# A change to a kernel

A Trainium2 kernel in raw Bass. Each change is traced through the code before it is run; then its result is given, and at the end why.

## The inputs

From the reference program:

~~~python
kernel_name = 'mk_flamingo_gated_d2_seqx_r4_414dc5'
~~~

The reference program's inputs, by name, type and shape:

~~~text
x: float32 [8, 112, 256]
ctx_768: float32 [8, 375, 192]
g_xattn: float32 [2]
g_ffn: float32 [2]
L0_xattn_Wq: float32 [256, 256]
L0_xattn_bq: float32 [256]
L0_xattn_Wk: float32 [192, 256]
L0_xattn_bk: float32 [256]
L0_xattn_Wv: float32 [192, 256]
L0_xattn_bv: float32 [256]
L0_xattn_Wo: float32 [256, 256]
L0_xattn_bo: float32 [256]
L0_ffn_ln_gamma: float32 [256]
L0_ffn_ln_beta: float32 [256]
L0_ffn_abel_w: float32 [256, 256]
L0_ffn_abel_b: float32 [256]
L0_ffn_moe_gate_w: float32 [256, 8]
L0_ffn_moe_gate_b: float32 [8]
L0_ffn_ew1: float32 [8, 256, 512]
L0_ffn_eb1: float32 [8, 512]
L0_ffn_ew2: float32 [8, 512, 256]
L0_ffn_eb2: float32 [8, 256]
L0_ffn_gens: float32 [3, 256, 256]
L0_ffn_gc_w: float32 [512, 1]
L0_ffn_gc_b: float32 [1]
L1_xattn_Wq: float32 [256, 1024]
L1_xattn_Wk: float32 [192, 1024]
L1_xattn_Wv: float32 [192, 1024]
L1_xattn_Wo: float32 [1024, 256]
L1_xattn_bo: float32 [256]
L1_xattn_q_down: float32 [256, 32]
L1_xattn_q_up: float32 [32, 1024]
L1_xattn_q_alpha: float32 [1]
L1_xattn_k_down: float32 [192, 32]
L1_xattn_k_up: float32 [32, 1024]
L1_xattn_k_alpha: float32 [1]
L1_xattn_v_down: float32 [192, 32]
L1_xattn_v_up: float32 [32, 1024]
L1_xattn_v_alpha: float32 [1]
L1_xattn_o_down: float32 [1024, 32]
L1_xattn_o_up: float32 [32, 256]
L1_xattn_o_alpha: float32 [1]
L1_xattn_Wk_ipa: float32 [192, 1024]
L1_xattn_Wv_ipa: float32 [192, 1024]
L1_ffn_Wg_s: float32 [512, 256]
L1_ffn_Wu_s: float32 [512, 256]
L1_ffn_Wd_s: float32 [256, 512]
L1_ffn_Wg: float32 [8, 512, 256]
L1_ffn_Wu: float32 [8, 512, 256]
L1_ffn_Wd: float32 [8, 256, 512]
L1_ffn_Wr: float32 [8, 256]
L1_ffn_rb: float32 [8]
~~~

## The kernel

This version passes the check below. Parts that the changes do not touch are left out, as marked.

~~~python
from contextlib import ExitStack
import concourse.bass as bass
from concourse import mybir
F32 = mybir.dt.float32
F16 = mybir.dt.float16
U32 = mybir.dt.uint32
ALU = mybir.AluOpType
ACT = mybir.ActivationFunctionType
AX = mybir.AxisListType
B, S, C = 8, 112, 256
KV, CKV = 375, 192
H = 16
# ... lines 13 to 15 left out
T = B * S
HT = T // 2
E = 8
FF = 512
NM = FF // 128
WS = 64.0
CLAMP = 10000.0
EPS = 1e-5
IPA = 4
ORG = KV - IPA
RANK = 32
HS = 16.0
OS = 16.0
NP = H // 2
SQ, DEG = 2, 8
# ... lines 31 to 39 left out
STAGE_N = 3072
# ... lines 41 to 45 left out
SLOTS = 128
NT = (2 * T - E) // SLOTS + E
STEPS = B + NT
PIECE = 512
PIECES = 6
PIECES0 = 4
CUTS0 = E * PIECES0
# ... lines 53 to 58 stand in the diff
        self.width = H * dim
        self.tiles = self.width // 128
# ... lines 61 to 97 left out
def build(nc, a, out):
    ctx = ExitStack()
    with ctx:
        def sb(name, shape, dt=F32):
            return ctx.enter_context(nc.sbuf_tensor(name, shape, dt))
        def sem(name):
            return ctx.enter_context(nc.semaphore(name))
        X = sb("X", [S, B, C])
        Y = sb("Y", [S, B, C])
# ... lines 107 to 110 left out
        ST = sb("ST", [128, 2, STAGE_N])
        W0 = sb("W0", [128, 2, PA0_N], F16)
# ... lines 113 to 128 left out
        qflat = qz[:, :, :, :, :].rearrange("p a q h n -> p (a q h n)")
# ... lines 130 to 135 left out
        sums = sb("sums", [S, 2, H])
        rinv = sb("rinv", [S, H])
        tg = sb("tg", [S, 4])
        tgs = sb("tgs", [S, 4])
# ... lines 140 to 145 left out
        m8 = sb("m8", [S, B, 8])
        i8 = sb("i8", [S, B, 8], U32)
        i8f = sb("i8f", [S, B, 8])
        w12 = sb("w12", [S, 4, B])
# ... lines 150 to 159 left out
        SP2 = ctx.enter_context(nc.psum_tensor("sp", [128, 2, 512], F32))
# ... lines 161 to 163 left out
        SB_, TB_, OBK, GB = pb[0:2], pb[2:4], pb[4:6], pb[6:8]
        w1_dram = nc.dram_tensor("w1_scratch", [128, 2, 8 * 1024], F16).ap()
# ... lines 166 to 172 stand in the diff
        VF = V[:, :, :, :, :].rearrange("p a b c d -> p (a b c d)")
        AB = VF[0:S, 7168:7168 + 2 * B * C].bitcast(F32).rearrange("p (b c) -> p b c", b=B)
        junk = qflat[0:S, 7168 - 4 * C:7168].bitcast(F32).rearrange("p (b c) -> p b c", b=2)
        def factors(home):
# ... lines 177 to 180 left out
        ZF = ZA[:, :, :].rearrange("p b c -> p (b c)")
        cut_in = ZF[:, 0:2 * PIECE].rearrange("p (a n) -> p a n", a=2)
        cut_out = ZF[:, 2 * PIECE:4 * PIECE].bitcast(F16).rearrange("p (a q n) -> p a q n", a=2, q=2)
        zeros = W1[:, 0, 0:2 * C].bitcast(F32)
        W1F = W1[:, :, :].rearrange("p q n -> p (q n)")
        cF = cT[:, :, :, :].rearrange("p q k n -> p (q k n)")
        BLK = E * PIECE
# ... lines 188 to 190 left out
        for home, q, c, n in EARLY + LATE:
# ... lines 192 to 195 left out
        for home, q, c, n in HOMES0:
# ... lines 197 to 203 left out
        ys = ST1[:, 2304:2304 + 2 * C].rearrange("p (a n) -> p a n", a=2)
        high0, high1 = ST[:, 0, 1536:3072], ST[:, 1, 1536:3072]
        hf0 = high0[:, 0:2 * FF].rearrange("p (a n) -> p a n", a=2)
        ys0 = high0[:, 2 * FF:2 * FF + 2 * C].rearrange("p (a n) -> p a n", a=2)
# ... lines 208 to 211 left out
        old0 = [W0[:, q, 0:1024] for q in range(2)]
        merge_at = [ZF[:, 0:1024], WKV0[:, :, :].rearrange("p a n -> p (a n)").bitcast(F32)]
        spare = ZF[:, 1024:2048].bitcast(F16)
        merge_cut = [[spare[:, 0:1024], spare[:, 1024:2048]], old0]
# ... lines 216 to 222 stand in the diff
        below16 = rs(0, S // 2).bitcast(F16)
        all16 = rs(56, S // 2).bitcast(F16)
        earlier = rs(112, E * E).rearrange("p (e f) -> p e f", e=E)
# ... lines 226 to 229 left out
        used, base, upto = rs(340, E), rs(348, E), rs(356, E)
# ... lines 231 to 234 left out
        slot, slot_u = rs(708, 16), rs(724, 16).bitcast(U32)
        share = rs(740, 2 * B).rearrange("p (j b) -> p j b", j=2)
# ... lines 237 to 242 stand in the diff
            return W0[:, q, o + k * n:o + (k + 1) * n]
        def row(name, q):
            o, n = ROW[name]
            return RW[0:1, q, o:o + n]
        def bc(ap, shape):
            return ap.broadcast_to(shape)
        names = """x_in small_in ident_set ones_col const_set ones_set below_set eyes_set
# ... lines 250 to 261 stand in the diff
                s_mm1 mx_done1 exp_done1 t_mm1 hi_done1 lo_done1 pv_mm1 g_mm1 g_hi1 g_free1 r_done1 o_rd1
                ipa_patch1 ipa_sc1 ipa_z1 ipa_m1 ipa_e1 ipa_s1 ipa_r1 ipa_pn1 vi_in0 vi_in1
                rt_mm_0 rt_lg_0 rt_m8_0 rt_i8_0 rt_sm_0 rt_act_0 f_mm_0 f_act_0 f_dve_0
                rt_mm_1 rt_lg_1 rt_m8_1 rt_i8_1 rt_sm_1""".split():
# ... lines 266 to 283 left out
        for k in range(2):
            for g in range(2):
                c0, c1 = g * 4 * KV, (g + 1) * 4 * KV
# ... lines 287 to 291 left out
        LORA_CHUNKS = len(lora_parts)
        chunks1 = []
        for j, (c0, w, dst) in enumerate(lora_parts):
            rows = slice(2 * RANK, 3 * RANK) if j < 2 else slice(RANK, 2 * RANK)
            chunks1.append((3 * RANK, w, a["lora"][:, c0:c0 + w], dst, [(rows, 0, w, dst[rows, :])], []))
        def context_cut(dst, j):
            hi = dst[:, 0, j * 2048:(j + 1) * 2048]
            return hi, [(slice(0, 128), 0, 1024, dst[:, 1, j * 2048:j * 2048 + 1024]),
                        (slice(K2, 128), 1024, 1024, hi[K2:128, 1024:2048])]
        for j, name in enumerate(("ki", "vi")):
            chunks1.append((128, 2048, a["w1" + name], *context_cut(WI1, j), []))
        chunks = chunks0 + chunks1
# ... lines 304 to 310 stand in the diff
            for n in range(first, last):
                if F0 + 2 <= n < F0 + LORA_CHUNKS:
                    sp.wait_ge(s["chunk_lo"], n - 1)
                elif n >= STAGES:
# ... lines 315 to 318 left out
        NAMES = "qkvo"
        def factor_pairs(p):
            name, c0 = NAMES[p // 4], p % 4 * 512
# ... lines 322 to 356 left out
        def merge_lo(dve, h):
            dve.wait_ge(s["merge_hi"], h + 1)
            hi, lo = merge_cut[h % 2]
            rows = slice(0, 128)
# ... lines 361 to 386 left out
        def cut_hi(act, n):
            rows, cols, src, hi, lo, lora = chunks[n]
            chunk_arrived(act, n)
            act.activation(hi, staged(n, 0, cols), ACT.Copy,
                           scale=WS if n not in plain else 1.0).then_inc(s["chunk_hi"], 1)
# ... lines 392 to 394 left out
        def cut_lo(dve, n, j):
            part, c0, w, dst = lo_pieces(n)[j]
            if j == 0:
                dve.wait_ge(s["chunk_hi"], n + 1)
            x = dve.scalar_tensor_tensor(dst, staged(n, c0, w)[part], WS if n not in plain else 1.0,
                                         chunks[n][3][part, c0:c0 + w], ALU.mult, ALU.subtract)
            if j == len(lo_pieces(n)) - 1:
                x.then_inc(s["chunk_lo"], 1)
# ... lines 403 to 443 left out
        def turn_tensor(pe, r, src, ready):
            for n, (k, g) in enumerate(GROUPS):
                i = 4 * r + n
                if k == 0:
                    pe.wait_ge(*ready[g])
                if i >= 2:
                    pe.wait_ge(s["ln_tlo"], i - 1)
                for j in range(4):
                    mm = pe.transpose(turn_bank(r, i)[:, j * S:(j + 1) * S], src[:, 4 * g + j, k * 128:(k + 1) * 128],
                                      identf[0:S, 0:S])
                mm.then_inc(s["ln_tmm"], 1)
# ... lines 455 to 474 left out
        def counts(L):
            F, U = len(L.front), len(L.front) + len(L.out)
# ... lines 477 to 508 left out
        def front_done(L, bv, bs, which):
            F, U, _, _ = counts(L)
# ... lines 511 to 906 left out
                pool.tensor_scalar(whole, whole, WS, None, ALU.mult).then_inc(s["cut_up"], 1)
# ... lines 908 to 911 left out
                pool.tensor_copy(hi, whole).then_inc(s["cut_hi"], 1)
            else:
                pool.wait_ge(s["cut_hi"], n + 1)
                pool.tensor_tensor(lo, whole, hi, ALU.subtract).then_inc(s["cut_lo"], 1)
# ... lines 916 to 1040 left out
        def router_tensor(pe, l, turned):
            name, bias = ("gate", "gate_b") if l == 0 else ("router1", "rb")
            pe.wait_ge(s["ln_tlo"], turned)
            for b in range(B):
                dst = pb[4][0:S, b * E:(b + 1) * E]
# ... lines 1046 to 1053 left out
        def router_scalar(act, l):
# ... lines 1055 to 1057 left out
            else:
                act.wait_ge(s["rt_mm_1"], 1)
                act.activation(lg[:, :, :], pb[4][0:S, 0:B * E].rearrange("p (b e) -> p b e", b=B), ACT.Sigmoid,
                               scale=1.0 / WS).then_inc(s["rt_lg_1"], 1)
# ... lines 1062 to 1080 left out
        GATE, UP, XB, HB2, YB = pb[0:2], pb[2:4], pb[4], pb[5], pb[6:8]
        def rows(t):
# ... lines 1083 to 1087 left out
        def ranks_gpsimd(pool):
            pool.memset(all16, 1.0).then_inc(s["rank_set"], 1)
            pool.memset(oh16[:, 16, :], 0.0).then_inc(s["rank_set"], 1)
            pool.iota(full, [[SLOTS, 7]], base=0, channel_multiplier=0, allow_small_or_imprecise_dtypes=True)\
                .then_inc(s["rank_set"], 1)
            pool.iota(number, [[1, NT]], base=0, channel_multiplier=0, allow_small_or_imprecise_dtypes=True)\
                .then_inc(s["rank_set"], 1)
            pool.iota(expert, [[0, 1]], base=0, channel_multiplier=1, allow_small_or_imprecise_dtypes=True)\
# ... lines 1096 to 1101 stand in the diff
        def earlier_vector(dve):
            dve.wait_ge(s["ident_set"], 6)
            dve.tensor_tensor(earlier, bc(iota8[:, :].unsqueeze(2), [S, E, E]), bc(iota8[:, :].unsqueeze(1), [S, E, E]),
                              ALU.is_gt).then_inc(s["rank_cleared"], 1)
# ... lines 1106 to 1112 stand in the diff
            else:
                dve.tensor_scalar(tgs[:, 3:4], tg[:, 3:4], 1.0 / (WS * HS), None, ALU.mult)\
                   .then_inc(s["rank_cleared"], 1)
# ... lines 1116 to 1127 left out
            if l == 0:
                dve.tensor_tensor(w12[:, 2, :], m8[:, :, 0], m8[:, :, 1], ALU.subtract).then_inc(sm, 1)
                dve.wait_ge(s["rt_act_0"], 1)
                dve.tensor_scalar(w12[:, 1, :], w12[:, 0, :], -1.0, 1.0, ALU.mult, ALU.add).then_inc(sm, 1)
# ... lines 1132 to 1138 stand in the diff
            dve.tensor_tensor(several[:, :, 0:7], bc(counts_.unsqueeze(2), [S, E, 7]),
                              bc(full.unsqueeze(1), [S, E, 7]), ALU.is_gt).then_inc(done, 1)
            dve.wait_ge(done, d0 + 1)
# ... lines 1142 to 1157 left out
            dve.tensor_copy(slot_u, slot).then_inc(s["slot_set"], 1)
# ... lines 1159 to 1165 left out
            dve.tensor_scalar(owner_i, owner, float(E - 1), None, ALU.min).then_inc(s["owner_set"], 1)
            if l == 0:
                dve.tensor_scalar(owner, owner, float(E - 1), None, ALU.min).then_inc(s["sel_set"], 1)
# ... lines 1169 to 1172 left out
                dve.wait_ge(s["sel_set"], 2)
                dve.tensor_scalar(sel[:, :, :], sel[:, :, :], expert, None, ALU.is_equal).then_inc(s["sel_set"], 1)
                dve.tensor_scalar(sel16, owner[0:E, :], expert[0:E], HS, ALU.is_equal, ALU.mult)\
# ... lines 1176 to 1188 stand in the diff
            pe.wait_ge(s["bias_set"], 1)
            pe.wait_ge(s["sel_set"], 4)
            pe.matmul(pb[1][:, 0:NM * NT], b1T[:, :], sel[:, :, :].rearrange("p m i -> p (m i)"), start=True, stop=True)\
              .then_inc(s["bias_mm"], 1)
        def bias_vector(dve):
            dve.wait_ge(s["bias_mm"], 1)
            dve.tensor_copy(b1T[:, :], pb[0][0:E * NM, 0:128]).then_inc(s["bias_set"], 1)
            dve.wait_ge(s["bias_mm"], 2)
            dve.tensor_copy(tile_bias, pb[1][:, 0:NM * NT]).then_inc(s["bias_set"], 1)
        def tiles0_tensor(pe):
            owner_of = {}
            def turn_x(i):
                pe.wait_ge(s["xs_in"][i % 3], 16 * (i // 3 + 1))
                if i >= 1:
                    pe.wait_ge(s["x_lo"], i)
                for k in range(2):
                    mm = pe.transpose(XB[:, k * SLOTS:(k + 1) * SLOTS], xs0[:, i % 3, k * 128:(k + 1) * 128],
                                      identf[:, :])
                mm.then_inc(s["x_mm"], 1)
            def up(i):
# ... lines 1209 to 1225 left out
            def down(i):
# ... lines 1227 to 1229 left out
                dst = YB[i % 2][:, 0:C]
# ... lines 1231 to 1261 left out
        def cut_x0_vector(dve, i):
            dve.wait_ge(s["x_hi"], i + 1)
            dve.scalar_tensor_tensor(xsT0[:, i % 3, 1, :, :], XB[:, 0:C].rearrange("p (k n) -> p k n", k=2), 1.0,
                                     xsT0[:, i % 3, 0, :, :], ALU.mult, ALU.subtract).then_inc(s["x_lo"], 1)
# ... lines 1266 to 1282 stand in the diff
                    act.wait_ge(s["up_mm0"], i + 1)
                    if i >= 2:
                        act.wait_ge(s["h_lo"], i - 1)
                    for m in range(NM):
                        x = act.activation(hf0[:, i % 2, m * SLOTS:(m + 1) * SLOTS],
# ... lines 1288 to 1297 stand in the diff
        def tiles0_vector(dve):
            for i in range(2):
                cut_x0_vector(dve, i)
            for i in range(NT + 1):
                if i + 2 < NT:
                    cut_x0_vector(dve, i + 2)
                if i < NT:
# ... lines 1305 to 1308 left out
                    dve.tensor_scalar(hi, hf0[:, i % 2, :], HS, None, ALU.mult).then_inc(s["h_hi"], 1)
                    dve.wait_ge(s["h_hi"], i + 1)
                    dve.scalar_tensor_tensor(hTs0[:, i % 2, 1, :, :].rearrange("p k n -> p (k n)"), hf0[:, i % 2, :],
                                             HS, hi, ALU.mult, ALU.subtract).then_inc(s["h_lo"], 1)
                expm_vector(dve, units_beside(i))
                for p in PRODUCTS[i]:
# ... lines 1315 to 1357 stand in the diff
                    rows_in(3)
# ... lines 1359 to 1364 left out
        def tiles_tensor(pe):
# ... lines 1366 to 1391 left out
            def turn_h(t):
# ... lines 1393 to 1395 left out
                for m in range(NM):
                    mm = pe.transpose(HB2[:, m * SLOTS:m * SLOTS + rows(t)], hfs[0:rows(t), t % 2, m * 128:(m + 1) * 128],
                                      identf[0:rows(t), 0:rows(t)])
                mm.then_inc(s["h_mm"], 1)
            def turn_x(t):
                i = t - B
                pe.wait_ge(s["xs_in"][i % 3], 16 * (NT // 3 + i // 3 + 1))
                if i >= 1:
                    pe.wait_ge(s["x_lo"], NT + i)
                for k in range(2):
                    mm = pe.transpose(XB[:, k * SLOTS:(k + 1) * SLOTS], xs[:, i % 3, k * 128:(k + 1) * 128], identf[:, :])
                mm.then_inc(s["x_mm"], 1)
            def down(t):
                pe.wait_ge(s["h_lo"], NT + t + 1)
                if t >= 2:
                    pe.wait_ge(s["y_rd"], NT + t - 1)
                i = 0
                for k in range(NM):
                    for qa, qb in PARTS:
                        mm = pe.matmul(YB[t % 2][0:rows(t), 0:C], hTs[:, t % 2, qa, k, 0:rows(t)],
# ... lines 1416 to 1418 left out
            for t in range(STEPS + 2):
                if t < STEPS:
                    up(t)
                if t == 0:
# ... lines 1423 to 1428 stand in the diff
                    down(t - 2)
                for u in rows_ahead(t)[1:]:
                    turn_x(u)
        def tiles_scalar(act):
# ... lines 1433 to 1439 left out
            def cut_x(t):
                i = t - B
                act.wait_ge(s["x_mm"], NT + i + 1)
                if i >= 2:
                    act.wait_ge(s["up_mm2"], t - 1)
                act.activation(xsT[:, t % 2, 0, :, :], XB[:, 0:C].rearrange("p (k n) -> p k n", k=2), ACT.Copy)\
                   .then_inc(s["x_hi"], 1)
# ... lines 1447 to 1460 stand in the diff
                        act.wait_ge(s["h_f"], t - 1)
                    act.activation(sgs[0:rows(t), t % 2, :], GATE[t % 2][0:rows(t), :], ACT.Silu, scale=1.0 / WS)\
                       .then_inc(s["gate_act"], 1)
                if 1 <= t <= STEPS:
# ... lines 1465 to 1474 stand in the diff
                    dve.wait_ge(s["gate_act"], t + 1)
                    dve.wait_ge(s["up_mm2"], t + 1)
# ... lines 1477 to 1487 left out
                for u in rows_ahead(t):
                    dve.wait_ge(s["x_hi"], NT + u - B + 1)
                    dve.scalar_tensor_tensor(xsT[:, u % 2, 1, :, :], XB[:, 0:C].rearrange("p (k n) -> p k n", k=2), 1.0,
                                             xsT[:, u % 2, 0, :, :], ALU.mult, ALU.subtract).then_inc(s["x_lo"], 1)
                if 2 <= t < B + 2:
                    u = t - 2
# ... lines 1494 to 1524 stand in the diff
                    dst = home[:, 0:n * BLK].rearrange("p (c m) -> p c m", c=n)[:, :, e * PIECE:(e + 1) * PIECE]
                    sp.dma_start(dst, cut_dram[e + 1, :, q, c:c + n, :]).then_inc(s["routed_in"][1], 16)
        def tiles_sync(sp):
            sp.dma_start(SW, cut_dram[0, :, :, :, :]).then_inc(s["shared_in"][0], 16)
            weights_sync(sp, LATE)
            sp.wait_ge(s["scattered"], 16 * 4 * B)
            for i in range(NT):
# ... lines 1532 to 1540 stand in the diff
        for _ in range(SQ):
            EU += [("turn", g, 0) for g in range(3)] + [("square", g, 0) for g in range(3)]
        EU += [("turn", 0, 0), ("turn", 1, 0), ("pair", 1, 0), ("pair", 0, 0)]
        KEPT = [n for n, (kind, g, t) in enumerate(EU) if kind == "square" or (kind == "horner" and t == 1)]
        HORNER = 3 * (DEG - 1)
# ... lines 1546 to 1550 left out
        def expm_tensor(pe, units):
            for n in units:
                kind, g, t = EU[n]
                bank = exp_bank(n)
                if n == 0:
                    pe.wait_ge(s["e_lo"], 4)
                    pe.wait_ge(s["eyes_set"], 1)
                if kind == "pair":
                    pe.wait_ge(s["e_lo"], 4 + n)
                elif HORNER <= n < HORNER + 3:
                    pe.wait_ge(s["e_lo"], 4 + HORNER)
                elif n >= 2:
                    pe.wait_ge(s["e_lo"], 4 + n - (1 if n < HORNER else 2))
                if kind == "turn":
                    last = [i for i, k in enumerate(KEPT) if k < n and EU[k][1] == g][-1]
                    pe.wait_ge(s["e_f"], 6 + last + 1)
                    for c in range(2):
                        for m in range(2):
                            mm = pe.transpose(bank[:, c * 256 + m * 128:c * 256 + (m + 1) * 128],
                                              RF[:, g, m, c * 128:(c + 1) * 128], identf[:, :])
                else:
                    left = BT if kind == "horner" else RT
                    right = 2 if kind == "pair" else g
                    for m in range(2):
                        i = 0
                        for k in range(2):
                            if kind == "horner" and k == 1:
                                c0 = m * 256 + m * 128
                                pe.matmul(bank[:, c0:c0 + 128], eyes[:, 0, :], eyes[:, t - 1, :],
                                          start=False, stop=False)
                            for qa, qb in PARTS:
                                mm = pe.matmul(bank[:, m * 256:(m + 1) * 256], left[:, qa, g, k, m * 128:(m + 1) * 128],
                                               R16[:, qb, right, k, :], start=(i == 0), stop=(i == 5))
                                i += 1
                mm.then_inc(s["e_mm"], 1)
        GT = VF[:, 7168:7168 + 3072].bitcast(F32).rearrange("p (g n) -> p g n", g=3)
        def expm_first_scalar(act):
            act.wait_ge(s["e_in"], 32)
            act.activation(BT[:, 0, :, :, :].rearrange("p g k n -> p g (k n)"), GT, ACT.Copy,
                           scale=WS / 2 ** SQ).then_inc(s["e_hi"], 1)
# ... lines 1591 to 1625 left out
        def expm_vector(dve, units):
            for n in units:
# ... lines 1628 to 1635 left out
                dve.scalar_tensor_tensor(part[:, 1, :, :], src, unit_scale(n), part[:, 0, :, :], ALU.mult,
                                         ALU.subtract).then_inc(s["e_lo"], 1)
                if n == 22:
# ... lines 1639 to 1647 stand in the diff
            for b in range(B):
# ... lines 1649 to 1657 left out
        def gate_abel_vector(dve):
            dve.tensor_tensor(gam[:, 2, :], gam[:, 2, :], gam[:, 3, :], ALU.add).then_inc(s["mix"], 1)
            dve.wait_ge(s["mix"], 1)
            dve.wait_ge(s["f_act_0"], B)
            for b in range(B):
                if b >= 2:
                    dve.wait_ge(s["mix"], 1 + b - 2 + 1)
                dve.tensor_tensor_reduce(junk[:, b % 2, :], AB[:, b, :], gam[:, 2, :], 1.0, 0.0, ALU.mult,
                                         ALU.add, zz[:, 0, b:b + 1]).then_inc(s["mix"], 1)
        def residual_abel_vector(dve):
            dve.tensor_tensor(Y[:, :, :], Y[:, :, :], AB[:, :, :], ALU.add).then_inc(s["mix"], 1)
            dve.wait_ge(s["mix"], B + 2)
            dve.scalar_tensor_tensor(X[:, :, :].rearrange("p b c -> p (b c)"), Y[:, :, :].rearrange("p b c -> p (b c)"),
                                     tg[:, 1:2], X[:, :, :].rearrange("p b c -> p (b c)"), ALU.mult, ALU.add)\
               .then_inc(s["mix"], 1)
            dve.wait_ge(s["mix"], B + 3)
# ... lines 1674 to 1677 left out
        def mix_vector(dve):
            done = B + 3
# ... lines 1680 to 1694 left out
            dve.tensor_tensor(zz[:, 0, :], zz[:, 0, :], zz[:, 2, :], ALU.add).then_inc(s["mix"], 1)
            dve.wait_ge(s["f_act_0"], B + 1)
            dve.tensor_scalar(zz[:, 2, :], zz[:, 1, :], tg[:, 1:2], None, ALU.mult).then_inc(s["mix"], 1)
# ... lines 1698 to 1707 left out
        FFN0 = 2 + B
# ... lines 1709 to 1711 left out
        def _(sp):
# ... lines 1713 to 1718 left out
            chunks_sync(sp, 0, NC0)
# ... lines 1720 to 1727 stand in the diff
            pieces_stored(sp, CUTS0)
            for e in range(E):
                for home, q, c, n in HOMES0:
                    dst = home[:, 0:n * BLK].rearrange("p (c m) -> p c m", c=n)[:, :, e * PIECE:(e + 1) * PIECE]
# ... lines 1732 to 1739 stand in the diff
            for q, part in enumerate((vi_sb, vi_sb2)):
# ... lines 1741 to 1745 left out
            sp.wait_ge(s["g_free1"], G_ALL[1] - 2 * len(layers[1].out))
# ... lines 1747 to 1753 stand in the diff
            pool.wait_ge(s["below_set"], 1)
            pool.memset(zeros, 0.0).then_inc(s["zero_set"], 1)
# ... lines 1756 to 1782 left out
        def _(act):
# ... lines 1784 to 1794 left out
            act.wait_ge(s["e_lo"], 1)
# ... lines 1796 to 1803 stand in the diff
            ipa_scalar(act)
# ... lines 1805 to 1814 left out
        def _(dve):
# ... lines 1816 to 1833 left out
            affine(dve, 0, SPLIT_AT, s["ffn"])
            turn_vector(dve, 1)
            earlier_vector(dve)
# ... lines 1837 to 1851 stand in the diff
            expm_vector(dve, range(HORNER, len(EU)))
            turn_vector(dve, 2)
            cut_lo(dve, F0 + LORA_CHUNKS + 1, 1)
# ... lines 1855 to 1862 left out
            norm_vector(dve, 4, X, Y)
# ... lines 1864 to 1870 stand in the diff
            turn_tensor(pe, 0, Y, halves_of(0))
            pe.wait_ge(s["ln_tlo"], 4)
            pe.wait_ge(s["chunk_lo"], NC0)
# ... lines 1874 to 1877 left out
            turn_tensor(pe, 1, Z, [(s["ffn"], 2), (s["ffn_rest"], 2)])
# ... lines 1879 to 1889 stand in the diff
            ipa_tensor(pe)
            turn_tensor(pe, 3, Y, halves_of(3))
# ... lines 1892 to 1960 left out
~~~

## The check

Each version is built for the chip and then run in the instruction-level simulator with its race detector on. The run must end, and the outputs must be finite and agree with the reference within bounds. A version can fail by a data race, a semaphore race, a deadlock, NaN or inf, wrong values, a read of memory that it has not written, or a refusal by the build. The simulator fills memory that was never written with NaN and refuses most reads of bytes that still belong to an earlier tile.

## Change 1, to the kernel above

~~~diff
--- before.py
+++ after.py
@@ -53,6 +53,8 @@
 CUTS = CUTS0 + (E + 1) * PIECES
 FIRST_LAYER = 48
 HEAD = 12
+JUNK = T
+WLOW = 2048.0
 class Layer:
     def __init__(self, index, dim):
         self.index, self.dim = index, dim
@@ -166,7 +168,7 @@
         cut0_dram = nc.dram_tensor("cut_scratch0", [E, 128, 2, PIECES0, PIECE], F16).ap()
         cut_dram = nc.dram_tensor("cut_scratch", [E + 1, 128, 2, PIECES, PIECE], F16).ap()
         xs_dram = nc.dram_tensor("slots_in", [NT * SLOTS, C], F32).ap()
-        ys_dram = nc.dram_tensor("slots_out", [NT * SLOTS, C], F32).ap()
+        sum_dram = [nc.dram_tensor(f"sums{l}", [T + SLOTS, C], F32).ap() for l in range(2)]
         vi_dram = nc.dram_tensor("vi_scratch", [B * IPA, 2, 1024], F16).ap()
         kT = [[KT[:, (2 * p + q) * 3000:(2 * p + q + 1) * 3000].rearrange("p (t k) -> p t k", t=8)
                for q in range(2)] for p in range(2)]
@@ -216,7 +218,6 @@
         back0 = VF[0:S, 0:2 * B * C].bitcast(F32).rearrange("p (b n) -> p b n", b=B)
         sgs = ZF[:, 0:2 * FF].rearrange("p (a n) -> p a n", a=2)
         hfs = ZF[:, 2 * FF:4 * FF].rearrange("p (a n) -> p a n", a=2)
-        back = qflat[0:S, 0:2 * B * C].bitcast(F32).rearrange("p (b n) -> p b n", b=B)
         RS = wdTA[:, :, :].rearrange("p a n -> p (a n)").bitcast(F32)
         def rs(at, n):
             return RS[0:S, at:at + n]
@@ -237,6 +238,16 @@
         sel16, expert = rs(784, 12).bitcast(F16)[0:E, 0:NT], rs(797, 1)[0:E * NM]
         tile_bias = RS[:, 800:800 + NM * NT]
         unit = sb("unit", [E * NM, NM])
+        bounds = sb("bounds", [S, NT + 1])
+        lane = sb("lane", [S, SLOTS], F16)
+        token = sb("token", [S, 16], F16)
+        spare_row = sb("spare_row", [128, 1])
+        tile_no, weight_rest = sb("tile_no", [S, 16]), sb("weight_rest", [S, 16])
+        place, weight_hi, weight_lo = (sb(n, [S, 16], F16) for n in ("place", "weight_hi", "weight_lo"))
+        slot_weight = sb("slot_weight", [128, NT])
+        slot_empty = sb("slot_empty", [128, NT])
+        slot_row = sb("slot_row", [128, NT], U32)
+        table_homes = [(high1.bitcast(F16), W0[:, 0, :]), (qflat, qflat[:, 2736:3744])]
         sel = sb("sel", [E * NM, NM, NT])
         def w0(name, q, k):
             o, n = PA0[name]
@@ -250,12 +261,13 @@
             tanh_done lora_scale
             merge_mm merge_added merge_hi merge_lo w1_in chunk_hi chunk_lo
             ln_stats ln_aggr ln_small ln_sqrt ln_norm ln_tmm ln_thi ln_tlo
-            cut_up cut_hi cut_lo zero_set zero_out rank_set rank_cleared oh_set rank_mm rank owner_set slot_set
-            scattered sel_set bias_mm bias_set up_mm0 h_act0 moe_row gate_mm gate_act up_mm2 h_f h_mm h_hi h_lo y_mm y_rd x_mm x_hi x_lo
+            cut_up cut_hi cut_lo zero_set zero_out rank_set rank_cleared oh_set rank_mm rank owner_set slot_set table table_mm table_set
+            added0 added1 sum_set
+            scattered sel_set bias_mm bias_set up_mm0 h_act0 gate_mm gate_act up_mm2 h_f h_mm h_hi h_lo y_mm y_rd x_mm x_hi x_lo
             ipa_mm ipa_hi ipa_lo ipa_stored ipa_ctx ffn ffn_rest mix halves1""".split()
         s = {n: sem(n) for n in names}
         for n, count in (("piece_in", 2), ("piece_out", 2), ("merge_in", 2), ("merge_out", 2), ("shared_in", 1), ("routed_in", 2), ("xs_in", 3),
-                         ("ys_out", 2), ("back_in", B)):
+                         ("sum_in", 2)):
             s[n] = [sem(f"{n}{i}") for i in range(count)]
         s["chunk_in"] = [sem(f"chunk_in{i}") for i in range(STAGES)]
         for n in """s_mm0 qz_done0 mx_done0 clip_done0 exp_done0 t_mm0 hi_done0 pv_mm0 g_mm0 g_hi0 g_free0 r_done0 o_rd0
@@ -304,7 +316,8 @@
         F0 = len(chunks0)
         def staged(n, c0, w):
             if F0 <= n < F0 + LORA_CHUNKS:
-                return ST[0:chunks[n][0], (n - F0) % 2, 1536 + c0:1536 + c0 + w]
+                home = merge_at[1] if (n - F0) % 2 else high0
+                return home[0:chunks[n][0], c0:c0 + w]
             o = (n % STAGES) * CHUNK_N + c0
             return flat[0:chunks[n][0], o:o + w]
         def chunks_sync(sp, first, last):
@@ -1096,6 +1109,14 @@
                 .then_inc(s["rank_set"], 1)
             pool.iota(unit[:, :], [[1, NM]], base=0, channel_multiplier=0, allow_small_or_imprecise_dtypes=True)\
                 .then_inc(s["rank_set"], 1)
+            pool.iota(bounds[:, :], [[SLOTS, NT + 1]], base=0, channel_multiplier=0,
+                      allow_small_or_imprecise_dtypes=True).then_inc(s["rank_set"], 1)
+            pool.iota(lane[:, :], [[1, SLOTS]], base=0, channel_multiplier=0, allow_small_or_imprecise_dtypes=True)\
+                .then_inc(s["rank_set"], 1)
+            pool.iota(token[:, :], [[0, 2], [S, B]], base=1, channel_multiplier=1, allow_small_or_imprecise_dtypes=True)\
+                .then_inc(s["rank_set"], 1)
+            pool.iota(spare_row[:, :], [[0, 1]], base=JUNK + 1, channel_multiplier=1,
+                      allow_small_or_imprecise_dtypes=True).then_inc(s["rank_set"], 1)
             pool.wait_ge(s["rank_set"], 1)
             pool.affine_select(out=below16, in_=all16, compare_op=ALU.is_gt, fill=0.0, base=0, pattern=[[1, S]],
                                channel_multiplier=-1).then_inc(s["rank_set"], 1)
@@ -1106,7 +1127,7 @@
         def route_vector(dve, l):
             sm = s[f"rt_sm_{l}"]
             if l == 0:
-                dve.wait_ge(s["rank_set"], 7)
+                dve.wait_ge(s["rank_set"], 11)
                 dve.wait_ge(s["rt_mm_0"], 1)
                 dve.tensor_scalar(lg[:, :, :], pb[4][0:S, 0:B * E].rearrange("p (b e) -> p b e", b=B), 1.0 / WS,
                                   None, ALU.mult).then_inc(s["rt_lg_0"], 1)
@@ -1132,7 +1153,7 @@
             else:
                 dve.wait_ge(s["rank_cleared"], 2)
                 for j in range(2):
-                    dve.tensor_scalar(share[:, j, :], m8[:, :, j], tgs[:, 3:4], None, ALU.mult).then_inc(sm, 1)
+                    dve.tensor_scalar(share[:, j, :], m8[:, :, j], tg[:, 3:4], None, ALU.mult).then_inc(sm, 1)
             done, d0 = s["rank"], 10 * l
             counts_ = XB[0:S, 16 * E:17 * E]
             dve.wait_ge(s["rank_mm"], l + 1)
@@ -1176,13 +1197,82 @@
                    .then_inc(s["sel_set"], 1)
         def ranks_tensor(pe, l):
             flat16 = oh16.rearrange("p n e -> p (n e)")
-            pe.wait_ge(s["rank_set"], 7)
+            pe.wait_ge(s["rank_set"], 11)
             pe.wait_ge(s["oh_set"], 2 * l + 2)
             pe.matmul(XB[0:S, 0:17 * E], below16, flat16[:, 0:17 * E], start=True, stop=False)
             for d in range(1, 17):
                 w = min(16, 17 - d) * E
                 mm = pe.matmul(XB[0:S, d * E:d * E + w], all16, flat16[:, 0:w], start=False, stop=(d == 16))
             mm.then_inc(s["rank_mm"], 1)
+        TABLE = 12
+        def table_parts(l):
+            home, values = table_homes[l]
+            chosen = home[0:S, 0:16 * SLOTS].rearrange("p (n m) -> p n m", n=16)
+            at_least = home[0:S, 2048:2048 + 16 * (NT + 1)].rearrange("p (n i) -> p n i", n=16)
+            in_tile = home[0:S, 2400:2400 + 16 * NT].rearrange("p (n i) -> p n i", n=16)
+            return chosen, at_least, in_tile, values[0:S, 0:3 * 16 * NT].rearrange("p (v n i) -> p v n i", v=3, n=16)
+        def table_vector(dve, l, first, last):
+            tab, d = s["table"], TABLE * l
+            chosen, at_least, in_tile, values = table_parts(l)
+            weights = (w12[:, 0:2, :] if l == 0 else share).rearrange("p j b -> p (j b)")
+            def of(x):
+                return bc(x.unsqueeze(2), [S, 16, NT])
+            for step in range(first, last):
+                if step == 0:
+                    dve.wait_ge(s["rank_set"], 11)
+                    dve.wait_ge(s[f"rt_sm_{l}"], 3)
+                    dve.wait_ge(s["slot_set"], l + 1)
+                    x = dve.tensor_tensor(at_least, bc(slot.unsqueeze(2), [S, 16, NT + 1]),
+                                          bc(bounds[:, :].unsqueeze(1), [S, 16, NT + 1]), ALU.is_ge)
+                elif step == 1:
+                    dve.wait_ge(tab, d + 1)
+                    x = dve.tensor_tensor(in_tile, at_least[:, :, 0:NT], at_least[:, :, 1:NT + 1], ALU.subtract)
+                elif step == 2:
+                    x = dve.tensor_reduce(tile_no[:, :], at_least[:, :, 1:NT + 1], AX.X, ALU.add)
+                elif step == 3:
+                    x = dve.tensor_copy(weight_hi[:, :], weights)
+                elif step == 4:
+                    dve.wait_ge(tab, d + 4)
+                    x = dve.tensor_tensor(weight_rest[:, :], weights, weight_hi[:, :], ALU.subtract)
+                elif step == 5:
+                    dve.wait_ge(tab, d + 5)
+                    x = dve.tensor_scalar(weight_lo[:, :], weight_rest[:, :], WLOW, None, ALU.mult)
+                elif step == 6:
+                    x = dve.scalar_tensor_tensor(place[:, :], tile_no[:, :], -float(SLOTS), slot, ALU.mult, ALU.add)
+                elif step in (7, 8, 9):
+                    dve.wait_ge(tab, d + 6)
+                    x = dve.tensor_tensor(values[:, step - 7, :, :], in_tile,
+                                          of((token, weight_hi, weight_lo)[step - 7][:, :]), ALU.mult)
+                else:
+                    dve.wait_ge(tab, d + 7)
+                    n = slice(8 * (step - 10), 8 * (step - 9))
+                    x = dve.tensor_tensor(chosen[:, n, :], bc(lane[:, :].unsqueeze(1), [S, 8, SLOTS]),
+                                          bc(place[:, n].unsqueeze(2), [S, 8, SLOTS]), ALU.is_equal)
+                x.then_inc(tab, 1)
+        TAB = XB[:, 448:448 + 3 * NT]
+        def table_tensor(pe, l):
+            pe.wait_ge(s["table"], TABLE * (l + 1))
+            chosen, _, _, values = table_parts(l)
+            for n in range(16):
+                mm = pe.matmul(TAB, chosen[:, n, :], values[:, :, n, :], start=(n == 0), stop=(n == 15))
+            mm.then_inc(s["table_mm"], 1)
+        def table_end_vector(dve, l):
+            done, d = s["table_set"], 4 * l
+            dve.wait_ge(s["table_mm"], l + 1)
+            dve.tensor_scalar(slot_weight[:, :], TAB[:, 2 * NT:3 * NT], 1.0 / WLOW, None, ALU.mult).then_inc(done, 1)
+            dve.tensor_scalar(slot_empty[:, :], TAB[:, 0:NT], 1.0, spare_row[:, 0:1], ALU.is_lt, ALU.mult)\
+               .then_inc(done, 1)
+            dve.wait_ge(done, d + 2)
+            dve.scalar_tensor_tensor(slot_row[:, :], TAB[:, 0:NT], -1.0, slot_empty[:, :], ALU.add, ALU.add)\
+               .then_inc(done, 1)
+            dve.tensor_tensor(slot_weight[:, :], TAB[:, NT:2 * NT], slot_weight[:, :], ALU.add).then_inc(done, 1)
+        def add_gpsimd(pool, l, i, source):
+            if i == 0:
+                pool.wait_ge(s["table_set"], 4 * (l + 1))
+            else:
+                pool.wait_ge(s[f"added{l}"], 16 * i)
+            pool.indirect_dma_start(sum_dram[l][:, :], bass.IndirectOffsetOnAxis(ap=slot_row[:, i:i + 1], axis=0),
+                                    source, None, compute_op=ALU.add).then_inc(s[f"added{l}"], 16)
         def bias_tensor(pe):
             pe.transpose(pb[0][0:E * NM, 0:128], b1[:, :, :].rearrange("p e m -> p (e m)"), identf[:, :])\
               .then_inc(s["bias_mm"], 1)
@@ -1266,17 +1356,17 @@
         def tiles0_scalar(act):
             def give(i):
                 act.wait_ge(s["y_mm"], i + 1)
+                if i == 0:
+                    act.wait_ge(s["table_set"], 4)
                 if i >= 2:
-                    act.wait_ge(s["ys_out"][i % 2], 16 * (i // 2))
-                act.activation(ys0[:, i % 2, :], YB[i % 2][:, 0:C], ACT.Copy, scale=1.0 / (WS * HS))\
+                    act.wait_ge(s["added0"], 16 * (i - 1))
+                act.activation(ys0[:, i % 2, :], YB[i % 2][:, 0:C], ACT.Copy, scale=slot_weight[:, i:i + 1])\
                    .then_inc(s["y_rd"], 1)
-            def store(i):
-                act.wait_ge(s["y_rd"], i + 1)
-                act.dma_start(ys_dram[i * SLOTS:(i + 1) * SLOTS, :], ys0[:, i % 2, :]).then_inc(s["ys_out"][i % 2], 16)
             for i in range(2):
                 cut_x0_scalar(act, i)
             act.wait_ge(s["bias_set"], 2)
-            for i in range(NT + 2):
+            act.wait_ge(s["chunk_lo"], F0 + LORA_CHUNKS)
+            for i in range(NT + 1):
                 if i + 2 < NT:
                     cut_x0_scalar(act, i + 2)
                 if i < NT:
@@ -1288,10 +1378,8 @@
                                            pb[i % 2][:, m * SLOTS:(m + 1) * SLOTS], ACT.Gelu,
                                            bias=tile_bias[:, m * NT + i:m * NT + i + 1], scale=1.0 / WS)
                     x.then_inc(s["h_act0"], 1)
-                if 1 <= i < NT + 1:
+                if i >= 1:
                     give(i - 1)
-                if i >= 2:
-                    store(i - 2)
                 expm_scalar(act, units_beside(i))
                 for h in HIGHS[i]:
                     merge_hi(act, h)
@@ -1315,43 +1403,27 @@
                     merge_add(dve, p)
                 for h in LOWS[i]:
                     merge_lo(dve, h)
-        def places0(b):
-            return [(b, Y[:, b, :]), (B + b, back0[:, b, :])]
         def rows0_gpsimd(pool):
-            pool.wait_ge(s["zero_out"], 16)
+            pool.wait_ge(s["zero_out"], 16 * 3)
             pool.wait_ge(s["slot_set"], 1)
             for b in range(B):
-                for n, _ in places0(b):
+                for n in (b, B + b):
                     pool.indirect_dma_start(xs_dram[:, :], bass.IndirectOffsetOnAxis(ap=slot_u[:, n:n + 1], axis=0),
                                             Z[:, b, :], None).then_inc(s["scattered"], 16)
-            pool.wait_ge(s["scattered"], 16 * 2 * B)
-            for parity in range(2):
-                pool.wait_ge(s["ys_out"][parity], 16 * ((NT + 1 - parity) // 2))
-            pool.wait_ge(s["mix"], B + 3)
-            for b in range(B):
-                for n, dst in places0(b):
-                    pool.indirect_dma_start(dst, None, ys_dram[:, :],
-                                            bass.IndirectOffsetOnAxis(ap=slot_u[:, n:n + 1], axis=0))\
-                        .then_inc(s["back_in"][b], 16)
-        def combine0_vector(dve, b):
-            if b == 0:
-                dve.wait_ge(s["rt_sm_0"], 3)
-            dve.wait_ge(s["back_in"][b], 32)
-            (_, first), (_, second) = places0(b)
-            dve.tensor_scalar(first, first, w12[:, 0, b:b + 1], None, ALU.mult).then_inc(s["moe_row"], 1)
-            dve.wait_ge(s["moe_row"], 2 * b + 1)
-            dve.scalar_tensor_tensor(first, second, w12[:, 1, b:b + 1], first, ALU.mult, ALU.add)\
-               .then_inc(s["moe_row"], 1)
+            for i in range(NT):
+                pool.wait_ge(s["y_rd"], i + 1)
+                add_gpsimd(pool, 0, i, ys0[:, i % 2, :])
         def tiles0_sync(sp):
             def rows_in(i):
                 if i >= 3:
                     sp.wait_ge(s["x_mm"], i - 2)
                 sp.dma_start(xs0[:, i % 3, :], xs_dram[i * SLOTS:(i + 1) * SLOTS, :]).then_inc(s["xs_in"][i % 3], 16)
-            sp.wait_ge(s["chunk_lo"], F0 + LORA_CHUNKS)
+            sp.wait_ge(s["table_mm"], 1)
             sp.wait_ge(s["scattered"], 16 * 2 * B)
             for i in range(3):
                 rows_in(i)
             merge_fetch(sp, 0)
+            sp.wait_ge(s["chunk_lo"], F0 + LORA_CHUNKS)
             merge_fetch(sp, 1)
             for i in range(NT + 4):
                 if i == 0:
@@ -1423,6 +1495,8 @@
                     ranks_tensor(pe, 1)
                 if 1 <= t <= STEPS:
                     turn_h(t - 1)
+                if t == 6:
+                    table_tensor(pe, 1)
                 for u in rows_ahead(t)[:1]:
                     turn_x(u)
                 if t >= 2:
@@ -1447,14 +1521,13 @@
             def give(t):
                 i = t - B
                 act.wait_ge(s["y_mm"], NT + t + 1)
+                if i == 0:
+                    act.wait_ge(s["table_set"], 8)
                 if i >= 2:
-                    act.wait_ge(s["ys_out"][i % 2], 16 * ((NT + 1 - i % 2) // 2 + i // 2))
-                act.activation(ys[:, i % 2, :], YB[t % 2][:, 0:C], ACT.Copy).then_inc(s["y_rd"], 1)
-            def store(t):
-                i = t - B
-                act.wait_ge(s["y_rd"], NT + t + 1)
-                act.dma_start(ys_dram[i * SLOTS:(i + 1) * SLOTS, :], ys[:, i % 2, :]).then_inc(s["ys_out"][i % 2], 16)
-            for t in range(STEPS + 3):
+                    act.wait_ge(s["added1"], 16 * (i - 1))
+                act.activation(ys[:, i % 2, :], YB[t % 2][:, 0:C], ACT.Copy, scale=slot_weight[:, i:i + 1])\
+                   .then_inc(s["y_rd"], 1)
+            for t in range(STEPS + 2):
                 if t < STEPS:
                     act.wait_ge(s["gate_mm"], t + 1)
                     if t >= 2:
@@ -1465,10 +1538,8 @@
                     cut_h(t - 1)
                 for u in rows_ahead(t):
                     cut_x(u)
-                if B + 2 <= t < STEPS + 2:
+                if t >= B + 2:
                     give(t - 2)
-                if t >= B + 3:
-                    store(t - 3)
         def tiles_vector(dve):
             for t in range(STEPS + 2):
                 if t < STEPS:
@@ -1494,31 +1565,21 @@
                     dve.wait_ge(s["y_mm"], NT + u + 1)
                     dve.scalar_tensor_tensor(X[:, u, :], YB[u % 2][0:S, 0:C], tgs[:, 3:4], X[:, u, :], ALU.mult,
                                              ALU.add).then_inc(s["y_rd"], 1)
-        def places(b):
-            return [(b, Y[:, b, :]), (B + b, back[:, b, :])]
+                if 1 <= t <= 5:
+                    table_vector(dve, 1, *((0, 3), (3, 7), (7, 10), (10, 11), (11, 12))[t - 1])
+                if t == 7:
+                    table_end_vector(dve, 1)
         def rows_gpsimd(pool):
-            pool.wait_ge(s["zero_out"], 16)
+            pool.wait_ge(s["zero_out"], 16 * 3)
             pool.wait_ge(s["slot_set"], 2)
             for b in range(B):
-                for n, _ in places(b):
+                for n in (b, B + b):
                     pool.indirect_dma_start(xs_dram[:, :], bass.IndirectOffsetOnAxis(ap=slot_u[:, n:n + 1], axis=0),
                                             Y[:, b, :], None).then_inc(s["scattered"], 16)
-            pool.wait_ge(s["scattered"], 16 * 4 * B)
-            for parity in range(2):
-                pool.wait_ge(s["ys_out"][parity], 32 * ((NT + 1 - parity) // 2))
-            for b in range(B):
-                for n, dst in places(b):
-                    pool.indirect_dma_start(dst, None, ys_dram[:, :],
-                                            bass.IndirectOffsetOnAxis(ap=slot_u[:, n:n + 1], axis=0))\
-                        .then_inc(s["back_in"][b], 16)
-        def combine_vector(dve):
-            dve.wait_ge(s["rt_sm_1"], 3)
-            for b in range(B):
-                dve.wait_ge(s["back_in"][b], 64)
-                for j, (n, g) in enumerate(places(b)):
-                    dve.scalar_tensor_tensor(X[:, b, :], g, share[:, j, b:b + 1], X[:, b, :], ALU.mult, ALU.add)\
-                       .then_inc(s["ffn"], 1)
-                    dve.wait_ge(s["ffn"], FFN0 + 2 * b + j + 1)
+            pool.wait_ge(s["sum_set"], 16)
+            for i in range(NT):
+                pool.wait_ge(s["y_rd"], NT + B + i + 1)
+                add_gpsimd(pool, 1, i, ys[:, i % 2, :])
         def weights_sync(sp, homes):
             for home, q, c, n in homes:
                 for e in range(E):
@@ -1532,9 +1593,12 @@
                 if i >= 3:
                     sp.wait_ge(s["x_mm"], NT + i - 2)
                 sp.dma_start(xs[:, i % 3, :], xs_dram[i * SLOTS:(i + 1) * SLOTS, :]).then_inc(s["xs_in"][i % 3], 16)
-            for b in range(0, B, 2):
-                sp.wait_ge(s["ffn"], FFN0 + 2 * b + 4)
-                sp.dma_start(out[b:b + 2].rearrange("b s c -> s b c"), X[:, b:b + 2, :]).then_inc(s["x_in"], 16)
+                if i == 2:
+                    sp.wait_ge(s["y_rd"], NT + B)
+                    sp.dma_start(sum_dram[1][0:T, :].rearrange("(b s) c -> s b c", b=B), X[:, :, :])\
+                      .then_inc(s["sum_set"], 16)
+            sp.wait_ge(s["added1"], 16 * NT)
+            sp.dma_start(out.rearrange("b s c -> (b s) c"), sum_dram[1][0:T, :]).then_inc(s["x_in"], 16)
         EU = []
         for t in range(DEG - 1, 0, -1):
             EU += [("horner", g, t) for g in range(3)]
@@ -1639,9 +1703,10 @@
                     own_context(dve)
                 if n in (28, 31, 34):
                     cut_lo(dve, F0 + LORA_CHUNKS + (n - 28) // 6, (n - 28) // 3 % 2)
-                for b in range(B):
-                    if n == len(EU) - 11 + b + b // 2:
-                        combine0_vector(dve, b)
+                if n == HORNER + 1:
+                    gate_abel_vector(dve)
+                if n == HORNER + 4:
+                    residual_abel_vector(dve)
         def mix_tensor(pe, turned):
             pe.wait_ge(s["ln_tlo"], turned)
             pe.wait_ge(s["e_lo"], 4 + len(EU))
@@ -1720,8 +1785,11 @@
             sp.wait_ge(s["zero_set"], 1)
             sp.dma_start(xs_dram.rearrange("(t p) c -> p t c", p=SLOTS), bc(zeros.unsqueeze(1), [128, NT, C]))\
                 .then_inc(s["zero_out"], 16)
+            sp.dma_start(sum_dram[0].rearrange("(t p) c -> p t c", p=SLOTS), bc(zeros.unsqueeze(1), [128, B, C]))\
+                .then_inc(s["zero_out"], 16)
+            sp.dma_start(sum_dram[1][T:T + SLOTS, :], zeros).then_inc(s["zero_out"], 16)
             pieces_sync(sp)
-            sp.wait_ge(s["zero_out"], 16)
+            sp.wait_ge(s["zero_out"], 16 * 3)
             sp.wait_ge(s["g_free0"], G_ALL[0])
             sp.dma_start(GT.rearrange("p g n -> p (g n)"), a["gens"][0, :, :]).then_inc(s["e_in"], 16)
             sp.dma_start(RF.rearrange("p g k n -> p (g k n)"), a["gens"][1, :, :]).then_inc(s["e_in"], 16)
@@ -1732,8 +1800,11 @@
                     sp.dma_start(dst, cut0_dram[e, :, q, c:c + n, :]).then_inc(s["routed_in"][0], 16)
             chunks_sync(sp, F0, F0 + LORA_CHUNKS)
             tiles0_sync(sp)
-            for parity in range(2):
-                sp.wait_ge(s["ys_out"][parity], 16 * ((NT + 1 - parity) // 2))
+            sp.wait_ge(s["added0"], 16 * NT)
+            for g in range(2):
+                rows = slice(g * HT, (g + 1) * HT)
+                sp.dma_start(back0[:, 4 * g:4 * g + 4, :], sum_dram[0][rows, :].rearrange("(b s) c -> s b c", s=S))\
+                  .then_inc(s["sum_in"][g], 16)
             chunks_sync(sp, F0 + LORA_CHUNKS, NC1)
             merged_sync(sp)
             sp.wait_ge(s["ipa_lo"], 3)
@@ -1747,7 +1818,7 @@
             weights_sync(sp, EARLY)
             sp.wait_ge(s["g_free1"], G_ALL[1])
             tiles_sync(sp)
-            sp.wait_ge(s["x_in"], 16 * 5)
+            sp.wait_ge(s["x_in"], 16 * 2)
         @block.gpsimd
         def _(pool):
             pool.memset(cT[K2:128, 1, 1, :], 1.0).then_inc(s["below_set"], 1)
@@ -1796,8 +1867,8 @@
             abel_scalar(act)
             for n in range(HEAD):
                 expm_scalar(act, [n])
-                if n % 2 and n // 2 < LORA_CHUNKS:
-                    cut_hi(act, F0 + n // 2)
+                if n < LORA_CHUNKS:
+                    cut_hi(act, F0 + n)
             tiles0_scalar(act)
             expm_scalar(act, range(HORNER, len(EU)))
             turn_scalar(act, 2)
@@ -1837,15 +1908,14 @@
             expm_first_vector(dve)
             eyes_vector(dve)
             route_vector(dve, 0)
+            table_vector(dve, 0, 0, TABLE)
             bias_vector(dve)
             for n in range(HEAD):
                 expm_vector(dve, [n])
-                if n == 2:
-                    gate_abel_vector(dve)
-                if n == 4:
-                    residual_abel_vector(dve)
-                if n >= 2 and n % 2 == 0 and n // 2 <= LORA_CHUNKS:
-                    cut_lo(dve, F0 + n // 2 - 1, 0)
+                if 1 <= n <= LORA_CHUNKS:
+                    cut_lo(dve, F0 + n - 1, 0)
+                if n == 6:
+                    table_end_vector(dve, 0)
             tiles0_vector(dve)
             for h in [h for i in range(NT + 1, NT + 4) for h in LOWS[i]]:
                 merge_lo(dve, h)
@@ -1864,7 +1934,6 @@
             turn_vector(dve, 4)
             route_vector(dve, 1)
             tiles_vector(dve)
-            combine_vector(dve)
         @block.tensor
         def _(pe):
             pe.wait_ge(s["ident_set"], 2)
@@ -1879,11 +1948,13 @@
             router_tensor(pe, 0, 8)
             abel_tensor(pe)
             bias_tensor(pe)
-            expm_tensor(pe, range(HEAD))
+            expm_tensor(pe, range(4))
+            table_tensor(pe, 0)
+            expm_tensor(pe, range(4, HEAD))
             tiles0_tensor(pe)
             pe.wait_ge(s["y_rd"], NT)
             expm_tensor(pe, range(HORNER, len(EU)))
-            turn_tensor(pe, 2, Y, [(s["moe_row"], B), (s["moe_row"], 2 * B)])
+            turn_tensor(pe, 2, back0, [(s["sum_in"][g], 16) for g in range(2)])
             mix_tensor(pe, 12)
             pe.wait_ge(s["chunk_lo"], NC1)
             pe.wait_ge(s["ipa_ctx"], 4)
~~~

### Trace

1. The diff, in order.
   - Constants: JUNK = T = 896, WLOW = 2048.
   - DRAM: `ys_dram` goes; `sum_dram[l]`, [1024, 256] each, comes.
   - SBUF: `back` goes; bounds, lane, token, spare_row, slot_weight, slot_empty and slot_row come, with `table_homes` over `high1`/W0 and over qflat.
   - Semaphores: table, table_mm, table_set, added0/1, sum_set, sum_in in; ys_out, back_in, moe_row out.
   - LoRA staging moves from the two ST halves to `high0` and `merge_at[1]`.
   - Four iotas are added, so rank_set 7 becomes 11.
   - `share` takes `tg` instead of `tgs`.
   - New table_vector, table_tensor, table_end_vector, add_gpsimd.
   - Both `give` functions scale by slot_weight; the stores and combines are removed.
   - sync: zero_out 16 becomes 48, back0 is loaded from sum_dram[0], out comes from sum_dram[1].
   - Abel work moves to expm units 22 and 25.
   - Turn 2 reads back0 instead of Y.

2. Sizes. NT = (1792-8)//128+8 = 21. TAB is XB[:, 448:511], inside the 512-column bank. at_least is 16*22 = 352, so 2048..2400; in_tile is 336, so 2400..2736; values are 3*336 = 1008, matching 2736:3744. high1 as F16 holds 3072 elements. sum_dram has 896+128 = 1024 rows = 8*128, which matches the zero fill `[128, B, C]`. These close.

3. Row numbers. token = 1 + s + 112*b, at most 896, exact in F16. The lane test gives 1 in one column per token and in_tile gives 1 in one tile, so an occupied slot's TAB entry is token and slot_row = token-1+0. An empty slot gives -1 + (897+p) = 896+p, at most 1023. Rows within one scatter are therefore distinct except for a token picked twice, and its two choices sit under different experts, hence in different tiles. The Trainium skill's DMA page warns that duplicates inside one accumulating DMA are lost and that accumulates over the same bytes need a semaphore wait between them. `pool.wait_ge(s[f"added{l}"], 16 * i)` gives that wait before each. The accumulate issues from GpSimd, which is the engine it requires. Closed.

4. Initial contents. sum_dram[0] is zeroed and `pool.wait_ge(s["zero_out"], 16 * 3)` covers it. sum_dram[1][0:T] is written from X after `y_rd >= NT + B` and signalled by sum_set 16, which the pool waits on before its first add. The spare rows are zeroed by the third fill. Closed.

5. Source buffers. Layer 0: add i waits y_rd i+1; give(i) for i >= 2 waits added0 16*(i-1), so add i-2 has completed. At i = 2 that is 16; at i = 20 it is 304. Layer 1: y_rd counts NT + B + i + 1, and added1 has the same pattern. Each accumulate semaphore has only one DMA in flight, so no partial count can be met. Closed.

6. Do the new waits deadlock? table_vector(0) needs rank_set, rt_sm_0 and slot_set, all earlier on its own path. The tensor engine waits table 12 after units 0..3; the vector engine waits table_mm 1 after unit 6, whose tensor work follows table_tensor(0). act reaches `chunk_lo, F0 + LORA_CHUNKS` after the head loops, in which cut_lo runs at units 1..LORA_CHUNKS. In layer 1 the steps finish at t = 5, table_tensor runs at t = 6, table_end at t = 7. No cycle is printed.

7. Staging overlap. hf0 and ys0 lie in high0; the new act wait on chunk_lo precedes their first write. merge_fetch(1) follows the same wait because merge_at[1] is now staging. rows_in waits table_mm 1 before loading, which protects the table if xs0 lies in high1; the definition of xs0 is left out. The chunk widths and WKV0's shape are left out too. No fault is shown.

8. Abel timing. HORNER = 3*7 = 21, so the calls fall after units 22 and 25. AB has to survive the layer-0 tiles. Which homes besides GT share VF 7168..11264 is left out. Y is no longer replaced by the MoE sum, and turn 2 was moved to back0. The remaining mix lines are left out, so no fault can be stated for either.

9. back0. sp waits added0 16*21 before both loads; the row blocks are 448 = 4*112, and each feeds four batches. The turn waits sum_in[g] 16. Ordered.

10. Units of the result in layer 0. Before: `act.activation(ys0..., ACT.Copy, scale=1.0 / (WS * HS))`, then weighting by w12. WS*HS = 64*16 = 1024. Now: `scale=slot_weight[:, i:i + 1]`. Does slot_weight carry 1/1024? `weights` is `w12[:, 0:2, :]`, and the printed `w12[:, 1]` = 1 - w12[:, 0] shows plain shares that sum to 1. weight_hi copies them, and weight_lo is the rest times 2048.

11. Following that through the table: in_tile and chosen are 0/1, so TAB[:, NT:2NT] is the high part and TAB[:, 2NT:3NT] is 2048 times the low part. table_end multiplies the low part by `1.0 / WLOW` and adds the high part unscaled. slot_weight is the bare weight, about 0.5 for a balanced pair. The hidden cut still multiplies by HS (`hf0..., HS, hi, ALU.mult`), and the up projection's `scale=1.0 / WS` shows the weight cut carries WS. YB thus still holds 1024 times the expert output. The sum in sum_dram[0] is 1024 times too large, and neither the load into back0 nor the changed lines after it divide.

12. Could layer 1 supply the factor? Before, `share` used tgs, printed as tg / (WS * HS), and give copied without scale. Now share uses `tg[:, 3:4]`, give uses slot_weight, and table_end is the same function. The routed sum is again 1024 times too large, while the shared part still uses tgs. The same factor is lost in both layers. These sums go straight to `out`, so even with a correct layer 0 the routed contribution is wrong.

13. Does the enlarged value overflow? Layer-0 routed outputs of order one become about 1000, below F16's range in the transposed cut unless elements exceed about 64. The magnitudes and the cut's scale are left out. Finite is likelier, inf possible.

14. XB in layer 1. table_end at vector t = 7 comes after that iteration's cut_x. The tensor engine's turn_x waits `xs_in` and, for i >= 1, `x_lo`, not table_set, so a later turn_x can write columns 0..255 of the bank whose columns 448..510 the vector engine reads. The PSUM page counts same-bank, same-quadrant access by two engines as a collision even at disjoint columns. rows_ahead and the waits in up() are left out, so whether another wait orders it stays open. Layer 0 is ordered: unit 11's tensor work needs e_lo 14, past unit 6.

15. Weighing. The missing 1/(WS*HS) holds on every schedule, in both layers, and shows as finite results far from the reference. The XB bank race is possible and would be reported earlier, but depends on unseen lines. Overflow is a smaller chance. The forecast is wrong values.

Verdict before the run: it gives wrong values (chance of passing: 8 in 100).

### Result

The version failed with a data race.

~~~text
PsumBankConflict: PSUM bank conflict (core 0): PE WRITE(pb4) and the earlier DVE READ(pb4) both use PSUM bank 4, partitions 0-31, and nothing orders them: the earlier instruction is DVE instruction #1227 and engine PE is only synchronized with DVE instructions through #1222.
Prior Instruction I-5511 : DVE TensorTensor out=[dt.float32@slot_weight_set:[[21, 128], [1, 21]]] in=[dt.float32@pb4_set+469:[[512, 128], [1, 21]], dt.float32@slot_weight_set:[[21, 128], [1, 21]]] op=AluOpType.add  update:S[table_set]++1
Current Instruction I-13756 :  PE Matmult wait:S[x_lo]>=22 out=[dt.float32@pb4_set:[[512, 128], [1, 128]]] in=[dt.float32@identf_set:[[128, 128], [1, 128]], dt.float32@ST_set+3328:[[6144, 128], [1, 128]]] start_tensor_calc=True stop_tensor_calc=True is_transpose=True tile_size=(128, 128) tile_position=(0, 0) 
~~~

## Trying a fix

Step 14 located the bank 4 race: PE I-13756, waiting x_lo>=22, is turn_x with i = 1; DVE I-5511 is table_end's last addition. The repair here is to make PE wait for table_set 8. Steps 10 to 12 found the separate lost 1/(WS*HS), restored once in table_end_vector for both layers.

~~~diff
--- before.py
+++ after.py
@@ -1260,5 +1260,6 @@
             done, d = s["table_set"], 4 * l
             dve.wait_ge(s["table_mm"], l + 1)
-            dve.tensor_scalar(slot_weight[:, :], TAB[:, 2 * NT:3 * NT], 1.0 / WLOW, None, ALU.mult).then_inc(done, 1)
+            dve.tensor_scalar(slot_weight[:, :], TAB[:, 2 * NT:3 * NT], 1.0 / (WLOW * WS * HS), None, ALU.mult)\
+               .then_inc(done, 1)
             dve.tensor_scalar(slot_empty[:, :], TAB[:, 0:NT], 1.0, spare_row[:, 0:1], ALU.is_lt, ALU.mult)\
                .then_inc(done, 1)
@@ -1266,5 +1267,6 @@
             dve.scalar_tensor_tensor(slot_row[:, :], TAB[:, 0:NT], -1.0, slot_empty[:, :], ALU.add, ALU.add)\
                .then_inc(done, 1)
-            dve.tensor_tensor(slot_weight[:, :], TAB[:, NT:2 * NT], slot_weight[:, :], ALU.add).then_inc(done, 1)
+            dve.scalar_tensor_tensor(slot_weight[:, :], TAB[:, NT:2 * NT], 1.0 / (WS * HS), slot_weight[:, :],
+                                     ALU.mult, ALU.add).then_inc(done, 1)
         def add_gpsimd(pool, l, i, source):
             if i == 0:
@@ -1475,4 +1477,6 @@
                 if i >= 1:
                     pe.wait_ge(s["x_lo"], NT + i)
+                if i == 1:
+                    pe.wait_ge(s["table_set"], 8)
                 for k in range(2):
                     mm = pe.transpose(XB[:, k * SLOTS:(k + 1) * SLOTS], xs[:, i % 3, k * 128:(k + 1) * 128], identf[:, :])
~~~

The eighth table_set increment follows every table read, so the second row transpose and all later ones become ordered behind them. DVE needs only earlier PE work to reach it, so a cycle is unlikely. Both weight halves now carry the power-of-two divisor. The main remaining risk is the X store: its y_rd count mixes DVE and ACT, and left-out rows_ahead lines decide whether ACT can count early or the new wait can block. Chance of passing: 77 in 100.

The patched version deadlocked.

~~~text
DeadlockException: Deadlock detected!
simulate(): machine quiescent with 7 timeline(s) still parked — deadlock:
  Core 0: SP waits for ACT, ACT waits for PE, PE waits for SP.
  The program has branches, so an instruction said to be still to come may never run.
  Core 0: SP is stuck at I-645 (DMACopy, kernel.py:1602): y_rd (Sem157) is 28 and must be >= 29. ACT I-3296 (Activation, kernel.py:1532) would add 1, but comes 9 instructions after I-3283, where ACT is stuck; 21 more instructions would add to it.
  Core 0: ACT is stuck at I-3283 (EventSemaphore, just before kernel.py:1523): x_mm (Sem158) is 24 and must be >= 25. PE I-13837 (Matmult, kernel.py:1482) would add 1, but comes 2 instructions after I-13835, where PE is stuck; 17 more instructions would add to it.
[cut]
~~~

### A second try, on top of the first

The race is gone with the first patch; its run then stops at a deadlock that the race had hidden. SP, at the sum_dram[1] store of X, needs y_rd 29 = NT + B and has 28, so the eighth DVE update of X is missing. ACT awaits x_mm 25 = NT + 4, the transpose for i = 3. PE turns those rows before down(7), likely because rows_ahead(9) holds 11, and they are not loaded: `if i == 2` makes SP wait for y_rd before its load of i = 3. So down(7), then DVE's update for u = 7, never comes. The change's placement set this off. The store must follow the i = 3 load but precede i = 4: ACT reaches give(8) after cut_x(12), likely in iteration 10, so its increment cannot replace DVE's.

~~~diff
--- before.py
+++ after.py
@@ -1598,5 +1598,5 @@
                     sp.wait_ge(s["x_mm"], NT + i - 2)
                 sp.dma_start(xs[:, i % 3, :], xs_dram[i * SLOTS:(i + 1) * SLOTS, :]).then_inc(s["xs_in"][i % 3], 16)
-                if i == 2:
+                if i == 3:
                     sp.wait_ge(s["y_rd"], NT + B)
                     sp.dma_start(sum_dram[1][0:T, :].rearrange("(b s) c -> s b c", b=B), X[:, :, :])\
~~~

With i = 3 loaded, PE can pass turn_x(11) and down(7), DVE can finish u = 7, and y_rd reaches 29. Keeping i = 4 behind that wait should hold ACT's first give back, so the count still means eight finished updates. The placement rests on one row tile per iteration there, taken from the message. Later accumulates and the restored scale have not yet been judged by a completed run, which leaves some risk. Chance of passing: 77 in 100.

The patched version passed the check.

The run confirms that race and deadlock are gone and the values pass; the patched version was not run on a chip. The patch cures both, giving up the overlap of turn 9 with the table read and storing X later. The tries' `rows_ahead` contents are guesses; the scale hunk was never tested alone. `y_rd` still mixes two engines' counts in layer 1: a semaphore for `give` would mend that.

## Why change 1 failed

Row 8's cut must lie at t = 7 or earlier, since at t = 8 the vector engine first waits `up_mm2` 9, which needs it; the table reads follow the cuts of t = 7. So that cut's count cannot cover them. The columns do not overlap, but by the Trainium skill's PSUM page bank × quadrant decides, not address. Before the change, the bank's rank counts were read before `slot_set`, and the row loads that each turn awaits came after the scatters behind it. On a chip, an overlap in time raises `PSUM_COLLISION` and can corrupt the weights read, by the same page (not run).

The deadlock's rule is separate: an in-order queue must not wait for a result that needs a load standing later in that queue. The old `out` stores came after all the row loads, so they blocked none.

The trace in hindsight. Step 14 found the pair but left it "open" behind `rows_ahead`, and step 15 ranked it below the scale. The printed waits place row 8's cut once it is taken that `up(8)`, whose body is left out, reads that cut. No printed wait on the PE side covers the table reads, and the message says that none does.

Step 6 looked for cycles in the table waits and act's `chunk_lo` wait alone, and step 4 closed the store of X as ordering without asking what its `y_rd` wait holds up on SP. The second run shows that cycle.

Step 4 also passed over the mixed count: in layer 1 the vector residual and the scalar `give` both increment `y_rd`, and down(8) needs only NT + 7. In the patched version the load of i = 4 stays behind the store's wait, which likely holds `give(8)` back; that rests on left-out lines. The passing run reports no early release. Step 5 holds for its source buffers, since the residual supplies at most eight counts.

The lost 1/(WS * HS) in steps 10 to 12 is supported by the code. The patched version restores it in both terms; its effect alone was not run.

To carry over. When a small result is placed in spare columns of a PSUM bank that other work reuses, check that the next writer's wait covers the last read of that result, not merely an earlier read of the bank. When a wait is put into a queue of loads, check that what it waits for needs none of the loads behind it. When a new wait uses a counted semaphore that two engines increment, or a second engine begins to increment one, check which increments can make up the count of each wait on it.
